# A change to a kernel

A Trainium2 kernel in raw Bass. Each change is traced through the code before it is run; then its result is given, and at the end why.

## The inputs

From the reference program:

~~~python
kernel_name = 'mk_adaln_attn_ffn_d1_seqx_r2_8c72aa'
~~~

The reference program's inputs, by name, type and shape:

~~~text
x: float32 [2, 2048, 512]
cond_1024: float32 [2, 512]
L0_cond_conv_b: float32 [512]
L0_cond_Wp: float32 [512, 128]
L0_cond_bp: float32 [128]
L0_cond_Ws: float32 [512, 64]
L0_cond_bs: float32 [64]
L0_cond_A_log: float32 [64]
L0_cond_dt_log: float32 [64]
L0_cond_Wo: float32 [64, 512]
L0_cond_bo: float32 [512]
L0_attn_ln_g: float32 [512]
L0_attn_ln_b: float32 [512]
L0_attn_W_in: float32 [512, 2048]
L0_attn_conv_w: float32 [1024, 1, 4]
L0_attn_conv_b: float32 [1024]
L0_attn_W_b: float32 [1024, 16]
L0_attn_W_c: float32 [1024, 16]
L0_attn_W_delta: float32 [1024, 1024]
L0_attn_b_delta: float32 [1024]
L0_attn_log_A: float32 [1024, 16]
L0_attn_Dp: float32 [1024]
L0_attn_W_out: float32 [1024, 512]
L0_cond2_base_layer: float32 [512, 512]
L0_cond2_w1: float32 [512, 512]
L0_cond2_b1: float32 [512]
L0_cond2_w2: float32 [512, 8192]
L0_cond2_b2: float32 [8192]
L0_cond2_ln_g: float32 [512]
L0_cond2_ln_b: float32 [512]
L0_ffn_w1: float32 [2048, 512]
L0_ffn_b1: float32 [2048]
L0_ffn_w2: float32 [512, 2048]
L0_ffn_b2: float32 [512]
~~~

## The kernel

This version passes the check below. Parts that the changes do not touch are left out, as marked.

~~~python
from contextlib import ExitStack
import concourse.bass as bass
from concourse import mybir
ALU = mybir.AluOpType
ACT = mybir.ActivationFunctionType
F32 = mybir.dt.float32
BF16 = mybir.dt.bfloat16
AX = mybir.AxisListType
P = 128
B, L, D = 2, 2048, 512
T = 256
NBLK = B * L // T
NT = T // P
KD = D // P
N0 = 64
DI = 1024
ND = DI // P
NS = 16
G = 4
NG = NS // G
NQ = ND * NG
RING = 4
# ... lines 23 to 28 stand in the diff
V_TAP, V_CONVB, V_BP, V_BS, V_ALOG, V_DTLOG = 0, 8, 12, 13, 14, 15
# ... lines 30 to 36 stand in the diff
TURN = ["GT0", "GT1", "GT2"]
def jobs_of(k, bank):
    return [j for j in BANK if BANK[j] == bank and (k >= 1 or j not in BACK) and (0 <= k < NBLK or j not in TURN)
            and (k < NBLK - 1 or j in BACK + TURN)]
def jobs_before(job, k):
    bank = BANK[job]
    if isinstance(k, int):
        return sum(len(jobs_of(i, bank)) for i in range(-1, k)) + jobs_of(k, bank).index(job)
    mine = jobs_of(1, bank)
    first = len(jobs_of(-1, bank)) + len(jobs_of(0, bank))
    return len(mine) * k + (first - len(mine) + mine.index(job))
def wait(eng, sem, value):
    if isinstance(value, int) and value <= 0:
        return
    eng.wait_ge(sem, value)
def scan_phase(nc, V, big, s_big, vec, xT_in, w_p, w_s, w_o, w_in, w_bc, w_delta, w_out, f_w1, f_w2, c2_w1, c2_w2,
               lr_dram, x2_dram):
    ctx = ExitStack()
    with ctx:
        def sb(name, shape, dt=F32):
            return ctx.enter_context(nc.sbuf_tensor(name, shape, dt))
        def pb(name, shape, dt=F32):
            return ctx.enter_context(nc.psum_tensor(name, shape, dt))
        def sem(name):
            return ctx.enter_context(nc.semaphore(name))
# ... lines 62 to 64 left out
        Wo = sb("Wo", [N0 + 1, D])
        Win = big[0][:, :].rearrange("p (k c) -> p k c", k=KD)
        Wbc = sb("Wbc", [P, ND, 2 * NS])
        Wd = big[1][:, :].rearrange("p (k c) -> p k c", k=ND)
        Wout = sb("Wout", [P, ND, D])
        nA = sb("nA", [P, ND, NS])
        ident = sb("ident", [P, P])
        half = sb("half", [P, NT + G])
        sc0 = sb("sc0", [P, 8])
        xT = sb("xT", [P, KD, T + 1])
# ... lines 75 to 94 stand in the diff
        Bbc = sb("Bbc", [P, NS, T])
        Cbc = sb("Cbc", [P, NS, T])
        ring = sb("ring", [P, RING, G, T])
        Wp = ring[:, 0, 0:2, :].rearrange("p a (b c) -> p (a b) c", c=2 * N0)
        carry = sb("carry", [P, 2, ND, NS])
        xdp = sb("xdp", [P, 2, T])
        gbuf = sb("gbuf", [P, 2, NT, P])
        x2row = sb("x2row", [P, D])
        chunk = [v.rearrange("p (k c) -> p k c", k=KD) for v in (
            delta[:, 0, :, :].rearrange("p a b -> p (a b)"), zs[:, 0, :, :].rearrange("p a b -> p (a b)"),
            xb[:, 0, :, :].rearrange("p a b -> p (a b)"))]
        wfree = Wtap[:, :, :, :].rearrange("p a b c -> p (a b c)")
        ct = wfree[:, 0:6 * KD].rearrange("p (i d b) -> p i d b", i=3, b=2)
# ... lines 108 to 119 stand in the diff
        s_w = [sem(f"s_w{i}") for i in range(8)]
        s_xload = sem("s_xload")
        s_ident = sem("s_ident")
        s_zero = sem("s_zero")
# ... lines 124 to 126 left out
        full = [sem(f"bank_full{i}") for i in range(2)]
        free = [sem(f"bank_free{i}") for i in range(2)]
        s_e0 = sem("s_e0")
        s_tanh = sem("s_tanh")
        s_l0 = sem("s_l0")
        s_c0 = sem("s_c0")
# ... lines 133 to 147 stand in the diff
        s_bl = [sem(f"s_bl{g}") for g in range(NG)]
        s_cl = [sem(f"s_cl{g}") for g in range(NG)]
        s_dexp = sem("s_dexp")
        s_dmin = sem("s_dmin")
        s_dln = sem("s_dln")
        s_delta = sem("s_delta")
# ... lines 154 to 183 left out
        def delta_ready(eng, k, dt):
            eng.wait_ge(s_delta, 4 * k + dt // 2 + 1)
        LATE = 2
        def row_slot(c):
            return 10 + c * 22 // (NCH - LATE)
        @block.sync
        def _(sp):
# ... lines 191 to 198 stand in the diff
            sp.dma_start(Wout[:, :, :], w_out).then_inc(s_w[6], 16)
# ... lines 200 to 205 stand in the diff
                    sp.wait_ge(s_gate, ND * k)
                    sp.dma_start(chunk[1], c2_w2[0]).then_inc(s_chunk[0], 16)
                    sp.wait_ge(full[BANK["DL3"]], jobs_before("DL3", k - 1) + 1)
                    for i, w in enumerate((f_w1, f_w2)):
                        sp.dma_start(big[i][:, :], w).then_inc(s_big[i], 16)
                if back:
                    for tt in range(NT):
                        sp.wait_ge(free[BANK[f"WOUT{tt}"]], jobs_before(f"WOUT{tt}", k) + 1)
                        sp.dma_start(x2_dram[bass.ds(k - 1, 1), tt].rearrange("a p d -> (a p) d"),
                                     x2row[:, :]).then_inc(s_st[tt], 16)
                if last:
                    def keep_row(c):
                        sp.wait_ge(s_rowcp, c + 1)
                        sp.dma_start(lr_dram[c], xw[:, c % 2, :]).then_inc(s_rowst[c % 2], 16)
                    for c in range(1, NCH):
                        if c == 1:
                            sp.wait_ge(full[BANK["WOUT1"]], jobs_before("WOUT1", k) + 1)
# ... lines 223 to 232 left out
                if front:
                    bpar = 1 - par
                    sp.wait_ge(free[BANK["BC"]], jobs_before("BC", k) + 1)
                    sp.dma_start(bc_dram[bpar], bcs[:, :]).then_inc(s_bcw, 16)
                    sp.wait_ge(s_bcw, 16 * n + 16)
                    def bload(g):
                        if scan:
                            sp.wait_ge(s_bx, NQ * n - NG + g + 1)
                        sp.dma_start(Bbc[:, G * g:G * g + G, :],
                                     bc_dram[bpar:bpar + 1, G * g:G * g + G, :].to_broadcast([P, G, T]))\
                            .then_inc(s_bl[g], 16)
                    def cload(g):
                        if scan:
                            sp.wait_ge(s_hc, NQ * n - NG + g + 1)
# ... lines 247 to 258 stand in the diff
                step(2 * i + 1, 1, True, True, True)
                step(2 * i + 2, 0, True, True, True)
            step(NBLK - 3, 1, True, True, True)
            step(NBLK - 2, 0, True, True, True)
            step(NBLK - 1, 1, False, True, True)
            step(NBLK, 0, False, True, False)
            sp.wait_ge(s_st[0], 16 * NBLK)
            sp.wait_ge(s_st[1], 16 * NBLK + 16)
        @block.gpsimd
        def _(pool):
            nc.gpsimd.memset(ident[:, :], 1.0).then_inc(s_zero, 1)
            nc.gpsimd.memset(half[:, 0:NT], -0.5).then_inc(s_zero, 1)
            nc.gpsimd.memset(half[:, NT:NT + G], 1.0).then_inc(s_zero, 1)
# ... lines 272 to 285 stand in the diff
                    dt, g = q // NG, q % NG
                    if front and q == 8:
                        rstd(k + 1)
                    if isinstance(k, int) and k == NBLK - 1:
                        if q == 0:
                            pool.wait_ge(full[BANK["PRJ"]], jobs_before("PRJ", k - 1) + 1)
# ... lines 292 to 316 left out
        def _(act):
# ... lines 318 to 323 left out
            def step(k, par, front, back, scan):
                n, fp = k + 1, 1 - par
                def take(job, step_of=k):
                    act.wait_ge(full[BANK[job]], jobs_before(job, step_of) + 1)
                    return work[BANK[job]]
                def prj():
# ... lines 330 to 332 left out
                    nc.scalar.activation(e0[:, :], ps[0:N0, 0:T], ACT.Exp, bias=sc0[0:N0, 4:5]).then_inc(s_e0, 1)
                    wait(act, s_c0, 6 * n)
                    nc.scalar.activation(c0[:, :], ps[N0:P, 0:T], ACT.Tanh, bias=sc0[N0:P, 4:5]).then_inc(s_tanh, 1)
                def prj_ln():
                    act.wait_ge(s_c0, 6 * n + 1)
                    nc.scalar.activation(e0[:, :], e0[:, :], ACT.Ln, bias=1.0).then_inc(s_l0, 1)
                def wout(tt):
                    job = f"WOUT{tt}"
                    ps = take(job)
                    if tt:
                        act.wait_ge(s_st[0], 16 * k)
# ... lines 344 to 367 stand in the diff
                        wait(act, s_gate, ND * k)
                    nc.scalar.activation(zs[:, fp, j // 2, 512 * (j % 2):512 * (j % 2) + 512], ps[:, :], ACT.Copy)\
# ... lines 370 to 387 stand in the diff
                def zsilu():
                    for j in range(NT * DI // 512):
                        act.wait_ge(free[BANK[f"Z{j}"]], jobs_before(f"Z{j}", k) + 1)
                    for tt in range(NT):
                        v = zs[:, fp, tt, :]
                        r = nc.scalar.activation(v, v, ACT.Silu)
                    r.then_inc(s_zs, 1)
                def bc():
                    ps = take("BC")
                    wait(act, s_bcw, 16 * n)
                    nc.scalar.activation(bcs[:, :], ps[0:2 * NS, 0:T], ACT.Copy).then_inc(free[BANK["BC"]], 1)
                def dexp(j, late):
# ... lines 400 to 403 left out
                    for m in range(2):
                        mt = 2 * j + m
                        bias = V[:, V_BD + mt:V_BD + mt + 1]
                        nc.scalar.activation(lnbuf[:, j % 2, T * m:T * m + T], ps[:, T * m:T * m + T], ACT.Exp,
                                             bias=bias).then_inc(s_dexp, 1)
# ... lines 409 to 414 left out
                def gT(pair, gp):
                    ps = take(f"GT{pair}")
                    nc.scalar.activation(xb[:, gp, 2 * pair:2 * pair + 2, :],
                                         ps[:, :].rearrange("p (m t) -> p m t", m=2), ACT.Copy)\
                        .then_inc(free[BANK[f"GT{pair}"]], 1)
                def gelu():
                    act.wait_ge(s_h, 1)
                    for m in range(KD):
                        r = nc.scalar.activation(hT[:, m, :], work[0][:, 8 + 2 * m:8 + 2 * m + 2], ACT.Gelu,
                                                 bias=V[:, V_C2B1 + m:V_C2B1 + m + 1])
                    r.then_inc(s_hT, 1)
                def rowcopy(c):
                    act.wait_ge(s_row, c + 1)
                    if c < 2:
                        act.wait_ge(s_delta, 4 * NBLK)
# ... lines 430 to 437 stand in the diff
                             27: [lambda: dexp(1, False)], 28: [lambda: dln(1, False), lambda: zcopy(3)],
                             30: [zsilu], 32: [lambda: dexp(2, False)]}
                scan_plan = {2: [lambda: dln(2, True)], 3: [lambda: dexp(3, True)], 4: [lambda: dln(3, True)]}
                turned = {13: 0, 20: 1, 28: 2}
# ... lines 442 to 447 stand in the diff
                        job()
                    for job in (next_plan.get(q, []) if front else []):
                        job()
                    if scan and q in turned:
                        gT(turned[q], par)
                    if isinstance(k, int) and k == NBLK - 1:
# ... lines 454 to 469 left out
                    for i in range(G):
                        s = G * g + i
                        r = nc.scalar.activation(a_ps[q % 2][:, i, :], delta[:, par, dt, :], ACT.Exp,
                                                 scale=nA[:, dt, s:s + 1])
# ... lines 474 to 476 left out
        def _(dve):
# ... lines 478 to 486 left out
            dve.tensor_scalar(sc0[0:N0, 3:4], sc0[0:N0, 2:3], 1.0, None, ALU.add).then_inc(s_setD, 1)
            dve.wait_ge(s_ident, 1)
            dve.tensor_scalar(nA[:, :, :], nA[:, :, :], -1.0, None, ALU.mult).then_inc(s_setD, 1)
            dve.wait_ge(s_w[0], 16)
            for tap in range(2):
                for d in range(KD):
# ... lines 493 to 498 stand in the diff
                n, fp = k + 1, 1 - par
                def gates0():
                    dve.wait_ge(s_e0, n + 1)
                    dve.tensor_scalar(e0[:, :], e0[:, :], CAP, None, ALU.min).then_inc(s_c0, 1)
                def scan0():
                    base = 6 * n
                    ps = work[BANK["PRJ"]]
                    dve.wait_ge(s_l0, n + 1)
                    dve.scalar_tensor_tensor(e0[:, :], ps[0:N0, 0:T], sc0[0:N0, 4:5], e0[:, :],
                                             ALU.add, ALU.max).then_inc(s_c0, 1)
                    dve.wait_ge(s_c0, base + 2)
                    dve.scalar_tensor_tensor(st0[:, :], ps[0:N0, T:2 * T], V[0:N0, V_BS:V_BS + 1], e0[:, :],
                                             ALU.add, ALU.mult).then_inc(free[BANK["PRJ"]], 1)
                    dve.wait_ge(free[BANK["PRJ"]], jobs_before("PRJ", k) + 1)
                    dve.tensor_tensor_scan(st0[:, :], sc0[0:N0, 3:4].to_broadcast([N0, T]), st0[:, :], carry0[:, fp:fp + 1],
                                           ALU.mult, ALU.add).then_inc(s_c0, 1)
                    dve.wait_ge(s_tanh, n + 1)
                    dve.wait_ge(s_c0, base + 3)
                    dve.tensor_copy(carry0[:, fp:fp + 1], st0[:, T - 1:T]).then_inc(s_c0, 1)
                    dve.scalar_tensor_tensor(y0[0:N0, :], st0[:, :], sc0[0:N0, 1:2], c0[:, :],
                                             ALU.mult, ALU.mult).then_inc(s_c0, 1)
                def keep_y0():
# ... lines 521 to 563 stand in the diff
                def dmax(j, late):
                    dve.wait_ge(free[BANK[f"DL{j}"]], jobs_before(f"DL{j}", k - 1 if late else k) + 1)
                    dve.wait_ge(s_dln, 4 * (k if late else n) + j + 1)
                    d = delta[:, par if late else fp, 2 * j:2 * j + 2, :].rearrange("p a b -> p (a b)")
                    dve.tensor_tensor(d, d, lnbuf[:, j % 2, :], ALU.max).then_inc(s_delta, 1)
                def gate(dt, kk, gp):
                    dve.wait_ge(s_tr, NQ * kk + NG * dt + NG)
                    dve.wait_ge(s_zs, kk + 1)
                    if dt % 2 == 0 and (dt > 0 or back):
                        last = f"GT{(dt // 2 - 1) % (ND // 2)}"
                        dve.wait_ge(full[BANK[last]], jobs_before(last, k) + 1)
# ... lines 575 to 599 left out
                def bx(q):
# ... lines 601 to 610 left out
                    dve.tensor_tensor(ring[:, q % RING, :, :],
                                      u_ps.rearrange("p (a t) -> p a t", a=1).to_broadcast([P, G, T]),
                                      Bbc[:, G * g:G * g + G, :], ALU.mult).then_inc(s_bx, 1)
                def scans(q):
# ... lines 615 to 617 left out
                    for i in range(G):
                        s = G * g + i
                        r = dve.tensor_tensor_scan(ring[:, q % RING, i, :], a_ps[q % 2][:, i, :],
# ... lines 621 to 634 stand in the diff
                        job()
                    if isinstance(k, int) and k == NBLK - 1 and q in (3, 5, 7):
                        cond_norm((q - 3) // 2)
# ... lines 638 to 650 left out
        def _(pe):
            pe.wait_ge(s_w[0], 16)
            pe.wait_ge(s_vec, 16)
            for d in range(KD):
# ... lines 655 to 662 stand in the diff
                    if isinstance(k, int) and k == -1:
                        pe.wait_ge(s_w[i], 16)
                def give(job):
                    wait(pe, free[BANK[job]], jobs_before(job, k))
                    return work[BANK[job]]
                def prj(part):
                    ps = work[BANK["PRJ"]]
# ... lines 670 to 679 left out
                    else:
                        for d in range(KD):
                            r = pe.matmul(ps[0:N0, T:2 * T], Ws[:, d, :], xT[:, d, 1:T + 1],
                                          start=(d == 0), stop=(d == KD - 1))
                        r.then_inc(full[BANK["PRJ"]], 1)
                def wo(tt):
# ... lines 686 to 723 stand in the diff
                    pe.wait_ge(s_xb, 2 * n + 2)
                    for d in range(ND):
                        r = pe.matmul(ps[0:2 * NS, 0:T], Wbc[:, d, :], xb[:, fp, d, :],
                                      start=(d == 0), stop=(d == ND - 1))
                    r.then_inc(full[BANK["BC"]], 1)
                def dl(j, part):
# ... lines 730 to 737 left out
                    if part == 3:
                        r.then_inc(full[BANK[f"DL{j}"]], 1)
                def wout(tt, part):
                    job = f"WOUT{tt}"
                    ps = work[BANK[job]]
                    if part == 0:
                        give(job)
                        pe.wait_ge(free[BANK["GT3"]], jobs_before("GT3", k) + 1)
                        pe.wait_ge(s_c0, 6 * k)
                        pe.matmul(ps[:, :], y0k[:, fp, P * tt:P * tt + P], Wo[:, :], start=True, stop=False)
                    for d in ((0, 1), (2, 3, 4), (5, 6, 7))[part]:
                        r = pe.matmul(ps[:, :], xb[:, fp, d, P * tt:P * tt + P], Wout[:, d, :],
                                      start=False, stop=(d == ND - 1))
                    if part == 2:
                        r.then_inc(full[BANK[job]], 1)
                def turn_states(q, kk):
                    dt, g = q // NG, q % NG
                    if g == 0:
                        wait(pe, s_gate, ND * kk + dt)
                        pe.wait_ge(s_xdp, ND * kk + dt + 1)
# ... lines 758 to 767 left out
                def turn_gated(pair, kk):
# ... lines 769 to 792 left out
                def factor_row(c):
# ... lines 794 to 798 left out
                    for d in range(KD):
                        r = pe.matmul(work[0][0:2, :], hT[:, d, :], chunk[(c + 1) % 3][:, d, :],
                                      start=(d == 0), stop=(d == KD - 1))
                    r.then_inc(s_row, 1)
# ... lines 803 to 817 stand in the diff
                if isinstance(k, int) and k == 0:
# ... lines 819 to 824 stand in the diff
                        turn_states(q - 1, k)
                    for of, job, *which in plan.get(q, []):
                        if wanted[of]:
                            job(*which)
                    if isinstance(k, int) and k == NBLK - 1:
# ... lines 830 to 841 left out
def ffn_phase(nc, V, big, s_big, x_in, x2_dram, lr_dram, c2_b2, base, b1, b2, out):
    ctx = ExitStack()
    with ctx:
        def sb(name, shape, dt=F32):
            return ctx.enter_context(nc.sbuf_tensor(name, shape, dt))
        def pb(name, shape, dt=F32):
            return ctx.enter_context(nc.psum_tensor(name, shape, dt))
        def sem(name):
            return ctx.enter_context(nc.semaphore(name))
# ... lines 851 to 855 left out
        ident = sb("fident", [P, P])
# ... lines 857 to 861 left out
        with setup:
            def tb(name, shape, dt=F32):
                return setup.enter_context(nc.sbuf_tensor(name, shape, dt))
# ... lines 865 to 885 left out
            def _(pool):
# ... lines 887 to 891 left out
                nc.gpsimd.affine_select(out=ident[:, :], in_=ident[:, :], compare_op=ALU.is_equal, fill=0.0,
                                        base=0, pattern=[[-1, P]], channel_multiplier=1).then_inc(z["sel"], 1)
# ... lines 894 to 1029 left out
        def _(pool):
            def add(j, p):
# ... lines 1032 to 1152 left out
        def _(dve):
# ... lines 1154 to 1156 left out
            def factors(m, smax, done, j, wi):
                base = 5 * j
# ... lines 1159 to 1211 left out
def build(nc, a):
    x2_dram = nc.dram_tensor("x2_rows", (NBLK, NT, P, D), F32, kind="Internal").ap()
    lr_dram = nc.dram_tensor("lr_rows", (2 * RANK, 2, D), F32, kind="Internal").ap()
    with ExitStack() as ctx:
        V = ctx.enter_context(nc.sbuf_tensor("V", [P, NV], F32))
        big = [ctx.enter_context(nc.sbuf_tensor(f"big{i}", [P, KD * F], F32)) for i in range(2)]
        s_big = [ctx.enter_context(nc.semaphore(f"s_big{i}")) for i in range(2)]
# ... lines 1219 to 1222 left out
def kernel(**inputs):
# ... lines 1224 to 1245 left out
    xT = np.stack([xp[n % 2, :, :, (n // 2) * T:(n // 2) * T + T + 1].transpose(1, 0, 2) for n in range(NBLK)])
# ... lines 1247 to 1257 left out
        "base": tiles(i["L0_cond2_base_layer"]),
        "f_w1": tiles(i["L0_ffn_w1"].T).reshape(P, KD * F), "f_w2": tiles(i["L0_ffn_w2"].T).reshape(P, KF * D),
# ... lines 1260 to 1270 left out
~~~

## The check

Each version is built for the chip and then run in the instruction-level simulator with its race detector on. The run must end, and the outputs must be finite and agree with the reference within bounds. A version can fail by a data race, a semaphore race, a deadlock, NaN or inf, wrong values, a read of memory that it has not written, or a refusal by the build. The simulator fills memory that was never written with NaN and refuses most reads of bytes that still belong to an earlier tile.

## Change 1, to the kernel above

~~~diff
--- before.py
+++ after.py
@@ -23,6 +23,7 @@
 F = 2048
 KF = F // P
 RANK = 8
+NY = N0 + 2
 EPS = 1e-5
 MAGIC = 12582912.0
 CAP = 2.0 ** 40
@@ -30,7 +31,7 @@
 V_LNG, V_LNB, V_CW, V_CB, V_BD, V_DP, V_LOGA = 16, 20, 24, 56, 64, 72, 80
 V_COND, V_L2G, V_L2B, V_C2B1 = 208, 216, 220, 224
 NV = 228
-BANK = {"PRJ": 0, "GT3": 1, "WOUT0": 1, "WO0": 0, "WO1": 0, "WOUT1": 1, "XNT0": 0, "XNT1": 1, "GT0": 1,
+BANK = {"PRJ": 0, "GT3": 1, "WOUT0": 1, "WO0": 0, "WO1": 0, "WOUT1": 1, "YT": 0, "YB": 1, "GT0": 1,
         "XB0": 0, "XB1": 1, "XB2": 0, "XB3": 1, "Z0": 0, "Z1": 1, "Z2": 0, "GT1": 1, "BC": 1, "DL0": 0, "DL1": 1,
         "Z3": 0, "GT2": 1, "DL2": 0, "DL3": 1}
 BACK = ["GT3", "WOUT0", "WOUT1"]
@@ -75,20 +76,20 @@
         e0 = sb("e0", [N0, T])
         c0 = sb("c0", [N0, T])
         st0 = sb("st0", [N0, T])
-        y0 = sb("y0", [N0 + 1, T])
-        y0k = sb("y0k", [N0 + 1, 2, T])
+        y0 = sb("y0", [NY, T])
         carry0 = sb("carry0", [N0, 2])
         stat = sb("stat", [P, NT, 6])
         mv = sb("mv", [P, NT, 2])
         mark = sb("mark", [P, 1])
-        nrm = sb("nrm", [P, 3, NT])
-        xnT = xT[:, :, 0:T]
+        nrm = sb("nrm", [P, 2, NT])
         zs = sb("zs", [P, 2, NT, DI])
-        xbr_buf = sb("xbr", [P, 4 * (T + 3)])
-        xbr = xbr_buf[:, :].rearrange("p (s m t) -> p s m t", s=2, m=2)
-        lnbuf = xbr_buf[:, 0:2 * 2 * T].rearrange("p (s t) -> p s t", s=2)
-        xn = xbr_buf[:, 0:NT * D].rearrange("p (a d) -> p a d", a=NT)
-        chist = sb("chist", [P, 2, ND, 3])
+        ln_full = sb("lnbuf", [P, 2 * 2 * T])
+        lnbuf = ln_full[:, :].rearrange("p (s t) -> p s t", s=2)
+        Mx = big[0][0:NY, 0:4 * DI].rearrange("p (k c) -> p k c", k=4)
+        Mz = big[0][0:NY, 4 * DI:5 * DI]
+        y0k = big[0][0:N0 + 1, 6 * DI:6 * DI + 2 * T].rearrange("p (b t) -> p b t", b=2)
+        y0r = sb("y0r", [P, NT, NY])
+        y0s = sb("y0s", [NY, 2, T + 3])
         xb = sb("xb", [P, 2, ND, T])
         delta = sb("delta", [P, 2, ND, T])
         bcs = st0[0:2 * NS, :]
@@ -108,12 +109,17 @@
         cs = wfree[:, 32:36].rearrange("p (i b) -> p i b", i=2)
         hT = wfree[:, 40:40 + 2 * KD].rearrange("p (d b) -> p d b", b=2)
         ones = wfree[:, 128:128 + P]
-        xw = xbr_buf[0:2, 0:2 * D].rearrange("p (s c) -> p s c", s=2)
+        xw = ln_full[0:2, 0:2 * D].rearrange("p (s c) -> p s c", s=2)
+        Woc = gbuf[0:N0 + 1, :, :, :].rearrange("p a b c -> p (a b c)")
+        WoTg = xdp[:, :, :].rearrange("p a b -> p (a b)")[:, 0:KD * NY].rearrange("p (d n) -> p d n", d=KD)
+        MTk = ring[:, 1:RING, :, :].rearrange("p a b c -> p (a b c)")[:, 0:ND * 4 * NY]\
+            .rearrange("p (m k n) -> p m k n", m=ND, k=4)
         cond = V[:, V_COND:V_COND + 2 * KD].rearrange("p (d b) -> p d b", b=2)
         NCH = 2 * RANK
         a_ps = [pb(f"a_ps{i}", [P, G, T]) for i in range(2)]
         work = [pb(f"work{i}", [P, 512]) for i in range(2)]
         yT_ps = pb("yT_ps", [P, NT, P])
+        abank = [a_ps[i // 2][:, 2 * (i % 2):2 * (i % 2) + 2, :].rearrange("p a b -> p (a b)") for i in range(4)]
         u_full = pb("u_ps", [P, 512])
         u_ps = u_full[:, 0:T]
         s_vec = sem("s_vec")
@@ -133,15 +139,16 @@
         s_y0k = sem("s_y0k")
         s_stat = sem("s_stat")
         s_rstd = sem("s_rstd")
-        s_nrm = sem("s_nrm")
-        s_xn = sem("s_xn")
-        s_xnT = sem("s_xnT")
-        s_zcp = sem("s_zcp")
-        s_hin = sem("s_hin")
-        s_xbr = sem("s_xbr")
-        s_tap = sem("s_tap")
-        s_hout = sem("s_hout")
-        s_conv = sem("s_conv")
+        s_yh = sem("s_yh")
+        s_woc = sem("s_woc")
+        s_wot = sem("s_wot")
+        s_wog = sem("s_wog")
+        s_mz = sem("s_mz")
+        s_mzc = sem("s_mzc")
+        s_mxt = sem("s_mxt")
+        s_mxs = sem("s_mxs")
+        s_mxp = sem("s_mxp")
+        s_mxc = sem("s_mxc")
         s_xb = sem("s_xb")
         s_zs = sem("s_zs")
         s_bcw = sem("s_bcw")
@@ -191,8 +198,8 @@
             sp.dma_start(V[:, :], vec).then_inc(s_vec, 16)
             sp.dma_start(Wp[:, :, :], w_p).then_inc(s_w[0], 16)
             sp.dma_start(xT[:, :, :], xT_in[0]).then_inc(s_xload, 16)
+            sp.dma_start(Wo[:, :], w_o).then_inc(s_w[2], 16)
             sp.dma_start(Ws[:, :, :], w_s).then_inc(s_w[1], 16)
-            sp.dma_start(Wo[:, :], w_o).then_inc(s_w[2], 16)
             sp.dma_start(big[0][:, :], w_in).then_inc(s_w[3], 16)
             sp.dma_start(Wbc[:, :, :], w_bc).then_inc(s_w[4], 16)
             sp.dma_start(big[1][:, :], w_delta).then_inc(s_w[5], 16)
@@ -200,6 +207,10 @@
             def step(k, par, front, back, scan):
                 n = k + 1
                 last = isinstance(k, int) and k == NBLK - 1
+                if front and not (isinstance(k, int) and k == NBLK - 2):
+                    sp.wait_ge(full[BANK["PRJ"]], jobs_before("PRJ", k) + 1)
+                    sp.dma_start(xT[:, :, :], xT_in[bass.ds(n + 1, 1)].rearrange("a p k t -> (a p) k t"))\
+                        .then_inc(s_xload, 16)
                 if last:
                     sp.wait_ge(s_scan, NQ * k)
                     sp.dma_start(chunk[0], c2_w1).then_inc(s_cw1, 16)
@@ -247,12 +258,7 @@
                         sp.dma_start(Cbc[:, G * g:G * g + G, :],
                                      bc_dram[bpar:bpar + 1, NS + G * g:NS + G * g + G, :].to_broadcast([P, G, T]))\
                             .then_inc(s_cl[g], 16)
-                    bload(0), bload(1)
-                    if not (isinstance(k, int) and k == NBLK - 2):
-                        sp.wait_ge(full[BANK["Z3"]], jobs_before("Z3", k) + 1)
-                        sp.dma_start(xT[:, :, :], xT_in[bass.ds(n + 1, 1)].rearrange("a p k t -> (a p) k t"))\
-                            .then_inc(s_xload, 16)
-                    cload(0), bload(2), cload(1), bload(3), cload(2), cload(3)
+                    bload(0), bload(1), cload(0), bload(2), cload(1), bload(3), cload(2), cload(3)
             step(-1, 1, True, False, False)
             step(0, 0, True, False, True)
             with sp.Fori(0, (NBLK - 4) // 2) as i:
@@ -272,14 +278,15 @@
             nc.gpsimd.memset(y0[:, :], 1.0).then_inc(s_zero, 1)
             nc.gpsimd.memset(carry0[:, :], 0.0).then_inc(s_zero, 1)
             nc.gpsimd.memset(carry[:, :, :, :], 0.0).then_inc(s_zero, 1)
-            nc.gpsimd.memset(chist[:, :, :, :], 0.0).then_inc(s_zero, 1)
+            nc.gpsimd.memset(y0s[:, :, :], 0.0).then_inc(s_zero, 1)
+            nc.gpsimd.memset(y0r[:, :, :], 1.0).then_inc(s_zero, 1)
             nc.gpsimd.memset(x2row[:, :], 0.0).then_inc(s_st[1], 16)
-            pool.wait_ge(s_zero, 7)
+            pool.wait_ge(s_zero, 8)
             nc.gpsimd.affine_select(out=ident[:, :], in_=ident[:, :], compare_op=ALU.is_equal, fill=0.0,
                                     base=0, pattern=[[-1, P]], channel_multiplier=1).then_inc(s_ident, 1)
             ident1 = half[:, NT:NT + G].rearrange("p (g o) -> p g o", o=1)
             def rstd(n):
-                pool.wait_ge(s_stat, 4 * n + 4)
+                pool.wait_ge(s_stat, 2 * n + 2)
                 nc.gpsimd.tensor_tensor(nrm[:, 1, :], nrm[:, 0, :], half[:, 0:NT], ALU.pow).then_inc(s_rstd, 1)
             def step(k, par, front, back, scan):
                 for q in range(NQ):
@@ -344,24 +351,29 @@
                     else:
                         act.wait_ge(s_st[1], 16 * k)
                     nc.scalar.activation(x2row[:, :], ps[:, :], ACT.Copy).then_inc(free[BANK[job]], 1)
-                def x1copy(tt):
-                    ps = take(f"WO{tt}")
-                    wait(act, s_delta, 4 * n)
-                    nc.scalar.activation(xn[:, tt, :], ps[:, :], ACT.Copy).then_inc(free[BANK[f"WO{tt}"]], 1)
-                def norm():
-                    act.wait_ge(s_nrm, 2 * n + 2)
+                def y0scale():
+                    ps = take("YT")
+                    act.wait_ge(s_rstd, n + 1)
                     for tt in range(NT):
-                        r = nc.scalar.activation(xn[:, tt, :], xn[:, tt, :], ACT.Identity, bias=nrm[:, 2, tt:tt + 1],
+                        r = nc.scalar.activation(y0r[:, tt, 0:N0 + 1], ps[:, NY * tt:NY * tt + N0 + 1], ACT.Copy,
                                                  scale=nrm[:, 1, tt:tt + 1])
-                    r.then_inc(s_xn, 1)
-                def turn(j):
-                    ps = take(f"XNT{j}")
-                    for i in range(2):
-                        d = 2 * j + i
-                        r = nc.scalar.activation(xnT[:, d, :], ps[:, T * i:T * i + T], ACT.Identity,
-                                                 bias=V[:, V_LNB + d:V_LNB + d + 1],
-                                                 scale=V[:, V_LNG + d:V_LNG + d + 1])
-                    r.then_inc(free[BANK[f"XNT{j}"]], 1)
+                    r.then_inc(free[BANK["YT"]], 1)
+                def y0back():
+                    ps = take("YB")
+                    nc.scalar.activation(y0s[:, fp, 0:3], y0s[:, fp, T:T + 3], ACT.Copy).then_inc(s_yh, 1)
+                    act.wait_ge(s_yh, n + 1)
+                    nc.scalar.activation(y0s[:, fp, 3:T + 3], ps[0:NY, 0:T], ACT.Copy).then_inc(free[BANK["YB"]], 1)
+                def mz_copy():
+                    act.wait_ge(s_mz, 2)
+                    for c in range(2):
+                        nc.scalar.activation(Mz[:, 512 * c:512 * c + 512], abank[2 + c][0:NY, :], ACT.Copy)\
+                            .then_inc(s_mzc, 1)
+                def mx_copy():
+                    for m in range(ND):
+                        act.wait_ge(s_mxp, m + 1)
+                        nc.scalar.activation(Mx[:, :, P * m:P * m + P],
+                                             abank[2 + m % 2][0:NY, :].rearrange("p (k c) -> p k c", k=4), ACT.Copy)\
+                            .then_inc(s_mxc, 1)
                 def zcopy(j):
                     ps = take(f"Z{j}")
                     if j == 0:
@@ -370,18 +382,14 @@
                         .then_inc(free[BANK[f"Z{j}"]], 1)
                 def xcopy(j):
                     ps = take(f"XB{j}")
-                    if j >= 2:
-                        act.wait_ge(s_conv, 24 * n + 6 * (j - 1))
-                    nc.scalar.activation(xbr[:, j % 2, :, 3:T + 3], ps[:, :].rearrange("p (m t) -> p m t", m=2),
-                                         ACT.Copy).then_inc(s_xbr, 1)
                     for m in range(2):
                         mt = 2 * j + m
                         r = nc.scalar.activation(xb[:, fp, mt, :], ps[:, T * m:T * m + T], ACT.Identity,
-                                                 bias=V[:, V_CB + mt:V_CB + mt + 1],
-                                                 scale=V[:, V_CW + 4 * mt + 3:V_CW + 4 * mt + 4])
+                                                 bias=V[:, V_CB + mt:V_CB + mt + 1])
                     r.then_inc(free[BANK[f"XB{j}"]], 1)
                 def silu():
-                    act.wait_ge(s_conv, 24 * n + 24)
+                    for j in range(ND // 2):
+                        act.wait_ge(free[BANK[f"XB{j}"]], jobs_before(f"XB{j}", k) + 1)
                     for i in range(2):
                         v = xb[:, fp, 4 * i:4 * i + 4, :].rearrange("p a b -> p (a b)")
                         nc.scalar.activation(v, v, ACT.Silu).then_inc(s_xb, 1)
@@ -430,8 +438,7 @@
                     else:
                         act.wait_ge(s_rowst[c % 2], 16 * (c // 2))
                     nc.scalar.activation(xw[:, c % 2, :], work[0][0:2, :], ACT.Copy).then_inc(s_rowcp, 1)
-                next_plan = {5: [prj], 6: [prj_ln], 8: [lambda: x1copy(0)], 9: [lambda: x1copy(1)], 11: [norm],
-                             12: [lambda: turn(0), lambda: turn(1)], 14: [lambda: xcopy(0)],
+                next_plan = {5: [prj], 6: [prj_ln], 10: [y0scale], 11: [y0back], 14: [lambda: xcopy(0)],
                              15: [lambda: xcopy(1)], 16: [lambda: xcopy(2)], 17: [lambda: xcopy(3)],
                              18: [lambda: zcopy(0)], 19: [lambda: zcopy(1), silu], 21: [lambda: zcopy(2)],
                              22: [bc], 25: [lambda: dexp(0, False)], 26: [lambda: dln(0, False)],
@@ -442,6 +449,9 @@
                 back_plan = {6: [lambda: gT(ND // 2 - 1, fp)], 9: [lambda: wout(0)], 12: [lambda: wout(1)]}
                 for q in range(NQ + 1):
                     dt, g = q // NG, q % NG
+                    if isinstance(k, int) and k == -1 and q == 13:
+                        mz_copy()
+                        mx_copy()
                     for job in (scan_plan.get(q, []) if scan else []):
                         job()
                     for job in (back_plan.get(q, []) if back else []):
@@ -493,6 +503,18 @@
                     r = dve.tensor_scalar(Wtap[:, tap, d, :], Wp[:, d, :],
                                           V[:, V_TAP + 4 * tap + d:V_TAP + 4 * tap + d + 1], None, ALU.mult)
                 r.then_inc(s_setD, 1)
+            dve.wait_ge(s_w[2], 16)
+            dve.tensor_reduce(mark[0:N0 + 1, :], Wo[:, :], AX.X, ALU.add).then_inc(s_woc, 1)
+            dve.wait_ge(s_woc, 1)
+            dve.tensor_scalar(sc0[0:N0 + 1, 5:6], mark[0:N0 + 1, :], 1.0 / D, None, ALU.mult).then_inc(s_woc, 1)
+            dve.wait_ge(s_woc, 2)
+            dve.tensor_scalar(Woc, Wo[:, :], sc0[0:N0 + 1, 5:6], None, ALU.subtract).then_inc(s_woc, 1)
+            dve.tensor_copy(WoTg[:, :, N0 + 1], V[:, V_LNB:V_LNB + KD]).then_inc(s_wog, 1)
+            dve.wait_ge(s_wot, 1)
+            for d in range(KD):
+                r = dve.tensor_scalar(WoTg[:, d, 0:N0 + 1], abank[0][:, P * d:P * d + N0 + 1],
+                                      V[:, V_LNG + d:V_LNG + d + 1], None, ALU.mult)
+            r.then_inc(s_wog, 1)
             dve.wait_ge(s_biasmm, 1)
             dve.tensor_tensor(sc0[:, 4:5], work[0][:, 0:1], V[:, V_BP:V_BP + 1], ALU.add).then_inc(s_setD, 1)
             def step(k, par, front, back, scan):
@@ -521,43 +543,28 @@
                     if back:
                         dve.wait_ge(full[BANK["WOUT1"]], jobs_before("WOUT1", k) + 1)
                     dve.wait_ge(s_c0, 6 * n + 5)
-                    dve.tensor_copy(y0k[:, fp, :], y0[:, :]).then_inc(s_c0, 1)
+                    dve.tensor_copy(y0k[:, fp, :], y0[0:N0 + 1, :]).then_inc(s_c0, 1)
                 def stats():
                     for tt in range(NT):
-                        dve.wait_ge(free[BANK[f"WO{tt}"]], jobs_before(f"WO{tt}", k) + 1)
-                        dve.bn_stats(stat[:, tt, :], xn[:, tt, :]).then_inc(s_stat, 1)
-                    dve.wait_ge(s_stat, 4 * n + 2)
+                        job = f"WO{tt}"
+                        dve.wait_ge(full[BANK[job]], jobs_before(job, k) + 1)
+                        dve.bn_stats(stat[:, tt, :], work[BANK[job]][:, :]).then_inc(free[BANK[job]], 1)
+                    dve.wait_ge(free[BANK["WO1"]], jobs_before("WO1", k) + 1)
                     dve.memset(mark[:, :], 0.0)
                     for tt in range(NT):
                         r = dve.bn_aggr(mv[:, tt, :], stat[:, tt, :])
                     r.then_inc(s_stat, 1)
-                    dve.wait_ge(s_stat, 4 * n + 3)
+                    dve.wait_ge(s_stat, 2 * n + 1)
                     dve.tensor_scalar(nrm[:, 0, :], mv[:, :, 1], EPS, None, ALU.add).then_inc(s_stat, 1)
-                def stats2():
-                    dve.wait_ge(s_rstd, n + 1)
-                    dve.scalar_tensor_tensor(nrm[:, 2, :], mv[:, :, 0], -1.0, nrm[:, 1, :], ALU.mult, ALU.mult)\
-                        .then_inc(s_nrm, 2)
-                def hist(j):
-                    if j >= 2:
-                        dve.wait_ge(s_conv, 24 * n + 6 * (j - 1))
-                    else:
-                        dve.wait_ge(full[BANK["XNT1"]], jobs_before("XNT1", k) + 1)
-                        dve.wait_ge(full[BANK["XNT0"]], jobs_before("XNT0", k) + 1)
-                    dve.tensor_copy(xbr[:, j % 2, :, 0:3], chist[:, fp, 2 * j:2 * j + 2, :]).then_inc(s_hin, 1)
-                def conv(j):
-                    sl = j % 2
-                    dve.wait_ge(free[BANK[f"XB{j}"]], jobs_before(f"XB{j}", k) + 1)
-                    dve.wait_ge(s_hin, 4 * n + j + 1)
-                    dve.tensor_copy(chist[:, fp, 2 * j:2 * j + 2, :], xbr[:, sl, :, T:T + 3]).then_inc(s_hout, 1)
-                    base = 24 * n + 6 * j
-                    for c, tap in enumerate((2, 1, 0)):
-                        for m in range(2):
-                            mt = 2 * j + m
-                            if c:
-                                dve.wait_ge(s_conv, base + 2 * (c - 1) + m + 1)
-                            dve.scalar_tensor_tensor(xb[:, fp, mt, :], xbr[:, sl, m, tap:tap + T],
-                                                     V[:, V_CW + 4 * mt + tap:V_CW + 4 * mt + tap + 1],
-                                                     xb[:, fp, mt, :], ALU.mult, ALU.add).then_inc(s_conv, 1)
+                def mx_scale():
+                    for m in range(ND):
+                        if m % 4 == 0:
+                            dve.wait_ge(s_mxt, m // 4 + 1)
+                        ps = abank[m // 4][:, NY * (m % 4):NY * (m % 4) + NY]
+                        for tap in range(4):
+                            r = dve.tensor_scalar(MTk[:, m, tap, :], ps, V[:, V_CW + 4 * m + tap:V_CW + 4 * m + tap + 1],
+                                                  None, ALU.mult)
+                        r.then_inc(s_mxs, 1)
                 def dmin(j, late):
                     dve.wait_ge(s_dexp, 8 * (k if late else n) + 2 * j + 2)
                     dve.tensor_scalar(lnbuf[:, j % 2, :], lnbuf[:, j % 2, :], CAP, None, ALU.min).then_inc(s_dmin, 1)
@@ -621,14 +628,14 @@
                                                    ring[:, q % RING, i, :], carry[:, par, dt, s:s + 1],
                                                    ALU.mult, ALU.add)
                     r.then_inc(s_scan, 1)
-                next_plan = {4: [gates0], 5: [scan0], 8: [stats], 9: [stats2], 11: [keep_y0],
-                             12: [lambda: hist(0), lambda: hist(1)], 14: [lambda: conv(0), lambda: hist(2)],
-                             15: [lambda: conv(1), lambda: hist(3)], 16: [lambda: conv(2)], 17: [lambda: conv(3)],
+                next_plan = {4: [gates0], 5: [scan0], 8: [stats], 13: [keep_y0],
                              24: [lambda: dmin(0, False)], 25: [lambda: dmax(0, False)],
                              26: [lambda: dmin(1, False)], 27: [lambda: dmax(1, False)]}
                 scan_plan = {0: [lambda: dmin(2, True)], 2: [lambda: dmax(2, True), lambda: dmin(3, True)],
                              4: [lambda: dmax(3, True)]}
                 for q in range(NQ):
+                    if isinstance(k, int) and k == -1 and q == 12:
+                        mx_scale()
                     for job in (scan_plan.get(q, []) if scan else []):
                         job()
                     for job in (next_plan.get(q, []) if front else []):
@@ -655,8 +662,12 @@
                 r = pe.matmul(work[0][:, 0:1], Wp[:, d, :], V[:, V_CONVB + d:V_CONVB + d + 1],
                               start=(d == 0), stop=(d == KD - 1))
             r.then_inc(s_biasmm, 1)
+            pe.wait_ge(s_ident, 1)
+            pe.wait_ge(s_woc, 3)
+            for d in range(KD):
+                r = pe.transpose(abank[0][:, P * d:P * d + N0 + 1], Woc[:, P * d:P * d + P], ident[0:N0 + 1, 0:N0 + 1])
+            r.then_inc(s_wot, 1)
             pe.wait_ge(s_setD, 8)
-            pe.wait_ge(s_ident, 1)
             def step(k, par, front, back, scan):
                 n, fp = k + 1, 1 - par
                 def weights(i):
@@ -686,38 +697,61 @@
                     ps = give(f"WO{tt}")
                     weights(2)
                     pe.wait_ge(s_c0, 6 * n + 5)
-                    pe.matmul(ps[:, :], y0[:, P * tt:P * tt + P], Wo[:, :], start=True, stop=True)\
+                    pe.matmul(ps[:, :], y0[0:N0 + 1, P * tt:P * tt + P], Wo[:, :], start=True, stop=True)\
                         .then_inc(full[BANK[f"WO{tt}"]], 1)
-                def turn():
-                    pe.wait_ge(s_xn, n + 1)
-                    for j in range(2):
-                        ps = give(f"XNT{j}")
-                        for i in range(2):
-                            for tt in range(NT):
-                                d = 2 * j + i
-                                r = pe.transpose(ps[:, T * i + P * tt:T * i + P * tt + P],
-                                                 xn[:, tt, P * d:P * d + P], ident[:, :])
-                        r.then_inc(full[BANK[f"XNT{j}"]], 1)
+                def turn_y0():
+                    ps = give("YT")
+                    for tt in range(NT):
+                        r = pe.transpose(ps[:, NY * tt:NY * tt + NY], y0[:, P * tt:P * tt + P], ident[0:NY, 0:NY])
+                    r.then_inc(full[BANK["YT"]], 1)
+                def turn_back():
+                    ps = give("YB")
+                    pe.wait_ge(free[BANK["YT"]], jobs_before("YT", k) + 1)
+                    for tt in range(NT):
+                        r = pe.transpose(ps[0:NY, P * tt:P * tt + P], y0r[:, tt, :], ident[:, :])
+                    r.then_inc(full[BANK["YB"]], 1)
+                def make_m():
+                    weights(3)
+                    pe.wait_ge(s_wog, 2)
+                    for half in range(2):
+                        for m in range(4 * half, 4 * half + 4):
+                            for d in range(KD):
+                                r = pe.matmul(abank[half][:, NY * (m % 4):NY * (m % 4) + NY], Win[:, d, P * m:P * m + P],
+                                              WoTg[:, d, :], start=(d == 0), stop=(d == KD - 1))
+                        r.then_inc(s_mxt, 1)
+                    for c in range(2):
+                        for d in range(KD):
+                            r = pe.matmul(abank[2 + c][0:NY, :], WoTg[:, d, :],
+                                          Win[:, d, DI + 512 * c:DI + 512 * c + 512],
+                                          start=(d == 0), stop=(d == KD - 1))
+                        r.then_inc(s_mz, 1)
+                def turn_m():
+                    for m in range(ND):
+                        pe.wait_ge(s_mxs, m + 1)
+                        if m < 2:
+                            pe.wait_ge(s_mzc, m + 1)
+                        else:
+                            pe.wait_ge(s_mxc, m - 1)
+                        for tap in range(4):
+                            r = pe.transpose(abank[2 + m % 2][0:NY, P * tap:P * tap + P], MTk[:, m, tap, :], ident[:, :])
+                        r.then_inc(s_mxp, 1)
                 def x(j, m):
                     if j == 0 and m == 0:
-                        weights(3)
-                        for t in range(2):
-                            pe.wait_ge(free[BANK[f"XNT{t}"]], jobs_before(f"XNT{t}", k) + 1)
+                        pe.wait_ge(free[BANK["YB"]], jobs_before("YB", k) + 1)
+                        if isinstance(k, int) and k == -1:
+                            pe.wait_ge(s_mxc, ND)
                     ps = work[BANK[f"XB{j}"]] if m else give(f"XB{j}")
                     c = P * (2 * j + m)
-                    for d in range(KD):
-                        r = pe.matmul(ps[:, T * m:T * m + T], Win[:, d, c:c + P], xnT[:, d, :],
-                                      start=(d == 0), stop=(d == KD - 1))
+                    for tap in range(4):
+                        r = pe.matmul(ps[:, T * m:T * m + T], Mx[:, tap, c:c + P], y0s[:, fp, tap:tap + T],
+                                      start=(tap == 0), stop=(tap == 3))
                     if m:
                         r.then_inc(full[BANK[f"XB{j}"]], 1)
-                def z(j, part):
-                    ps = work[BANK[f"Z{j}"]] if part else give(f"Z{j}")
-                    tt, c = j // 2, DI + 512 * (j % 2)
-                    for d in (2 * part, 2 * part + 1):
-                        r = pe.matmul(ps[:, :], xnT[:, d, P * tt:P * tt + P], Win[:, d, c:c + 512],
-                                      start=(d == 0), stop=(d == KD - 1))
-                    if part:
-                        r.then_inc(full[BANK[f"Z{j}"]], 1)
+                def z(j):
+                    ps = give(f"Z{j}")
+                    tt, c = j // 2, 512 * (j % 2)
+                    pe.matmul(ps[:, :], y0s[:, fp, 3 + P * tt:3 + P * tt + P], Mz[:, c:c + 512],
+                              start=True, stop=True).then_inc(full[BANK[f"Z{j}"]], 1)
                 def bc():
                     ps = give("BC")
                     weights(4)
@@ -803,15 +837,15 @@
                 plan = {0: [("n", prj, 0), ("n", prj, 1)], 1: [("n", prj, 2)],
                         3: [("b", turn_gated, ND // 2 - 1, k - 1)], 4: [("b", wout, 0, 0)],
                         5: [("n", wo, 0), ("b", wout, 0, 1)], 6: [("b", wout, 0, 2), ("n", wo, 1)],
-                        7: [("b", wout, 1, 0)], 8: [("b", wout, 1, 1)], 9: [("b", wout, 1, 2)], 10: [("n", turn)],
+                        7: [("b", wout, 1, 0)], 8: [("b", wout, 1, 1)], 9: [("b", wout, 1, 2), ("n", turn_y0)],
+                        10: [("n", turn_back)],
                         11: [("s", turn_gated, 0, k), ("n", x, 0, 0), ("n", x, 0, 1)],
                         12: [("n", x, 1, 0), ("n", x, 1, 1)], 13: [("n", x, 2, 0), ("n", x, 2, 1)],
-                        14: [("n", x, 3, 0), ("n", x, 3, 1)], 15: [("n", z, 0, 0), ("n", z, 0, 1)],
-                        16: [("n", z, 1, 0), ("n", z, 1, 1)], 17: [("n", z, 2, 0)],
-                        18: [("n", z, 2, 1), ("s", turn_gated, 1, k)], 19: [("n", bc)],
+                        14: [("n", x, 3, 0), ("n", x, 3, 1)], 15: [("n", z, 0)], 16: [("n", z, 1)],
+                        18: [("n", z, 2), ("s", turn_gated, 1, k)], 19: [("n", bc)],
                         20: [("n", dl, 0, 0), ("n", dl, 0, 1)], 21: [("n", dl, 0, 2)],
                         22: [("n", dl, 0, 3), ("n", dl, 1, 0)], 23: [("n", dl, 1, 1), ("n", dl, 1, 2)],
-                        24: [("n", dl, 1, 3), ("n", z, 3, 0)], 25: [("n", z, 3, 1)],
+                        24: [("n", dl, 1, 3), ("n", z, 3)],
                         26: [("s", turn_gated, 2, k), ("n", dl, 2, 0)], 27: [("n", dl, 2, 1)],
                         28: [("n", dl, 2, 2), ("n", dl, 2, 3)], 29: [("n", dl, 3, 0)],
                         30: [("n", dl, 3, 1), ("n", dl, 3, 2)], 31: [("n", dl, 3, 3)]}
@@ -819,6 +853,10 @@
                     pe.wait_ge(s_w[6], 16)
                 wanted = {"b": back, "s": scan, "n": front}
                 for q in range(NQ):
+                    if isinstance(k, int) and k == -1 and q == 7:
+                        make_m()
+                    if isinstance(k, int) and k == -1 and q == 11:
+                        turn_m()
                     if back and q == 0:
                         turn_states(NQ - 1, k - 1)
                     if scan and q >= 1 and q % NG == 0:
~~~

### Trace

**Step 1, inventory.**
- `NY = 66`. `XNT0/XNT1` become `YT` (bank 0) and `YB` (bank 1).
- `y0` grows to 66 partitions. The separate `y0k`, `xbr_buf` and `chist` go. `lnbuf` gets its own tensor; `y0r` and `y0s` are new.
- `Mx`, `Mz` and `y0k` become views of `big[0]`.
- `Woc` is a view of `gbuf`, `WoTg` of `xdp`, `MTk` of ring slots 1 to 3, and `abank` of `a_ps`.
- Semaphores for norm, turn, history and conv go; `s_yh`, `s_woc`, `s_wot`, `s_wog`, `s_mz`, `s_mzc`, `s_mxt`, `s_mxs`, `s_mxp`, `s_mxc` come.
- SP: `Wo` loads before `Ws`; the `xT` reload moves to the head of the step.
- Pool: `s_zero` target is 8, `s_stat` target 2n+2.
- ACT: `y0scale`, `y0back`, `mz_copy`, `mx_copy`; `xcopy` and `silu` simplified.
- DVE: centring of `Wo`, `WoTg`, stats from PSUM, `mx_scale`; `keep_y0` moves to q=13.
- PE: transposes of `Woc`, `turn_y0`, `turn_back`, `make_m`, `turn_m`, new `x` and `z`.

**Step 2, sizes.** `abank[i]` is two rows of T=256, so 512 fp32, one bank. Four blocks of 66 columns use 264. `MTk` needs 8·4·66 = 2112 of 3072 columns. `WoTg` needs 264 of 512. `Woc` needs 512 of `gbuf`'s 2·2·128 = 512. SBUF per partition loses 2048+4144+192+8 and gains 4096+528+2072, net +304 bytes. That is small, and the total cannot be formed from the printed lines.

**Step 3, set-up chain.** `s_woc` goes 1, 2, 3 on DVE, each followed by its wait. PE takes `pe.wait_ge(s_woc, 3)`, transposes into `abank[0]`, and gives `s_wot` 1. DVE scales into `WoTg`, `s_wog` 2, which `make_m` awaits. Could `make_m` overwrite `abank[0]` while DVE reads it? `pe.wait_ge(s_wog, 2)` closes that. The transposes' operands are SBUF fp32 and the outputs PSUM, both legal.

**Step 4, composing.** `make_m` gives `s_mxt` 1, 2, then `s_mz` 1, 2. `mz_copy` waits for `s_mz` 2, so every Win read is complete before Mz overwrites columns 4096:5120. `mx_scale` waits for `s_mxt` 1 at m=0 and 2 at m=4. `turn_m` with m=0,1 waits for `s_mzc` 1,2 before reusing `abank[2]`, `abank[3]`; m=2 needs `s_mxc` 1 and m=7 needs 6, the copy of m=5 from the same bank. The bank reuse is ordered. `x` at k=-1 waits for `s_mxc` 8.
Is there a cycle at k=-1? PE q=11 needs DVE q=12, and DVE's q=8 stats need PE q=6 only. ACT's `mz_copy` at q=13 follows `y0back` at q=11, which needs PE q=10. No cycle.

**Step 5, y0k against Win.** `y0k` starts at column 6144, which is Win d=3, c=0..511, read by m=0..3 of `make_m`. The first `keep_y0` is at q=13 on DVE, after `mx_scale` waited for `s_mxt` 2. The Mz matmuls read c≥1024, so for d=3 they read columns from 7168 up. Setup is safe here.

**Step 6, y path.** `wo` reads `y0` after `s_c0` 6n+5. `stats` waits for the full WO bank and frees it. PE's `give("YT")` follows WO1 in bank 0. `y0scale` waits for `s_rstd` n+1 and scales 65 columns; column 65 stays 1 from the memset and carries LNB. `turn_back` waits for YT free. In `y0back` the history copy reads T:T+3 before the overwrite, guarded by `s_yh`. Index fp follows the batch parity, so the history is that of block n−2, zero at first. `s_zero` counts ident, half twice, y0, carry0, carry, y0s, y0r = 8. `s_stat` rises twice per step, matching 2n+2.

**Step 7, job order.** Bank 0: PRJ, WO0, WO1, YT, XB0, XB2, Z0, DL0, Z3, DL2. PE issues wo(0) q5, wo(1) q6, turn_y0 q9, x from q11, z(0) q15, z(2) q18, dl(0) q20, z(3) q24, dl(2) q26. Bank 1: GT3, WOUT0, WOUT1, YB, GT0, XB1, XB3, Z1, GT1, BC, DL1, GT2, DL3, also in order. `xT` is now read only by `prj`, so the reload after full PRJ is ordered.

**Step 8, the other writer of big[0].** Who else writes those bytes? SP in the last step, k = NBLK−1 = 15, keeps:
`sp.wait_ge(full[BANK["DL3"]], jobs_before("DL3", k - 1) + 1)` then `sp.dma_start(big[i][:, :], w).then_inc(s_big[i], 16)`.
With i=0 this writes `f_w1`, shaped `reshape(P, KD * F)`, over all 8192 columns. Mx and Mz are finished: front is False at 15, and DL3 of step 14 comes after z(3) on PE. That wait retires the projection readers, but not every reader of `y0k`.
`y0k` lives longer. `keep_y0` in step 13 writes block 14's copy, and step 14 writes block 15's. The reader is `pe.matmul(ps[:, :], y0k[:, fp, P * tt:P * tt + P], Wo[:, :], ...)`, in step 15 for block 14 and in step 16 for block 15.

**Step 9, is anything ordering it?** Before the DMA, SP waits for `s_scan` 32·15, for `s_gate` 120 and for DL3 of step 14. Gate 120 is the last gate of block 14, which falls before or around PE's wout at q=4 of step 15; it does not follow that matmul. On the PE side the printed waits are bank WOUT free, GT3 free and `s_c0` 6k; none is on `s_big`. The step 15 reads and the DMA write are therefore unordered.
The step 16 reads come a whole step after issue, again with no wait on `s_big`. The Trainium skill's DMA page says only the full completion semaphore shows that data has landed, and nothing printed in this phase awaits it. If it lands, columns 6144:6656 on partitions 0:65 hold `f_w1` values and the last block's x2 rows are wrong too.

**Step 10, remaining places.** `xw` sits in `ln_full` and `rowcopy` waits for `s_delta` 4·NBLK, so `lnbuf`'s users are done. ACT's a_ps writes in step 0 follow `mx_copy`, which implies all `s_mxs`. Lines 400 to 403 (`dexp`'s guards) are left out.

**Step 11, weighing.** One fault stands: the `f_w1` load at step 15 overwrites the relocated `y0k` while two steps of WOUT matmuls still need it. The pair has no ordering on any schedule, so the race detector should report it first; wrong values in late blocks would be the consequence behind it. The forecast is a data race on `big[0]`.

Verdict before the run: it fails with a data race (chance of passing: 4 in 100).

### Result

The version deadlocked.

~~~text
DeadlockException: Deadlock detected!
simulate(): machine quiescent with 9 timeline(s) still parked — deadlock:
  Core 0: ACT waits for PE, PE waits for ACT.
  The program has branches, so an instruction said to be still to come may never run.
  Core 0: ACT is stuck at I-1689 (Activation, kernel.py:363): bank_full1 (Sem118) is 20 and must be >= 21. PE I-5333 (Matmult, kernel.py:807) adds 1 on each pass of its loop, and PE is stuck in that loop at I-5476; 34 more instructions would add to it.
  Core 0: PE is stuck at I-5476 (RegisterAlu, just before kernel.py:711): bank_free1 (Sem120) is 19 and must be >= 20. ACT I-1586 (Activation, kernel.py:417) adds 1 on each pass of its loop, and ACT is stuck in that loop at I-1689; 35 more instructions would add to it.
  Core 0: DVE is stuck at I-3336 (EventSemaphore, just before kernel.py:627): s_a (Sem155) is 43 and must be >= 44. ACT I-1558 (Activation, kernel.py:482) adds 1 on each pass of its loop, and ACT is stuck in that loop at I-1689; 95 more instructions would add to it.
  Core 0: PL is stuck at I-647 (TensorTensor, kernel.py:316): s_scan (Sem156) is 43 and must be >= 44. DVE I-3119 (TensorScalarPtr, kernel.py:627) adds 1 on each pass of its loop, and DVE is stuck in that loop at I-3336; 95 more instructions would add to
~~~

## Trying a fix

In bank 1, jobs -1 and 0 number 7 and 10, so in step 1 `GT3`, `WOUT0`, `WOUT1`, `YB` are 17 to 20. ACT, in `y0back` at q=11, needs `bank_full1` 21, PE's `YB`. PE, in `turn_back` at q=10, needs `bank_free1` 20 in `give("YB")`, which is ACT's `wout(1)` at q=12. The entry `11: [y0back]` closes the cycle; steps -1 and 0 have no back jobs. DVE (`s_a` 43) and Pool (`s_scan` 43, line cut) follow. `y0back` must come after `wout(1)`; entry 12 suffices, since `back_plan` runs first, and keeps `gT(0)` at 13 behind it. Separately, steps 8 and 9 of the trace stand: `f_w1` overwrites `y0k`, so its load must follow the last WOUT matmul.

~~~diff
--- before.py
+++ after.py
@@ -218,6 +218,5 @@
                     sp.dma_start(chunk[1], c2_w2[0]).then_inc(s_chunk[0], 16)
                     sp.wait_ge(full[BANK["DL3"]], jobs_before("DL3", k - 1) + 1)
-                    for i, w in enumerate((f_w1, f_w2)):
-                        sp.dma_start(big[i][:, :], w).then_inc(s_big[i], 16)
+                    sp.dma_start(big[1][:, :], f_w2).then_inc(s_big[1], 16)
                 if back:
                     for tt in range(NT):
@@ -225,4 +224,6 @@
                         sp.dma_start(x2_dram[bass.ds(k - 1, 1), tt].rearrange("a p d -> (a p) d"),
                                      x2row[:, :]).then_inc(s_st[tt], 16)
+                if isinstance(k, int) and k == NBLK:
+                    sp.dma_start(big[0][:, :], f_w1).then_inc(s_big[0], 16)
                 if last:
                     def keep_row(c):
@@ -439,5 +440,5 @@
                         act.wait_ge(s_rowst[c % 2], 16 * (c // 2))
                     nc.scalar.activation(xw[:, c % 2, :], work[0][0:2, :], ACT.Copy).then_inc(s_rowcp, 1)
-                next_plan = {5: [prj], 6: [prj_ln], 10: [y0scale], 11: [y0back], 14: [lambda: xcopy(0)],
+                next_plan = {5: [prj], 6: [prj_ln], 10: [y0scale], 12: [y0back], 14: [lambda: xcopy(0)],
                              15: [lambda: xcopy(1)], 16: [lambda: xcopy(2)], 17: [lambda: xcopy(3)],
                              18: [lambda: zcopy(0)], 19: [lambda: zcopy(1), silu], 21: [lambda: zcopy(2)],
~~~

ACT now runs `wout(1)` before `y0back`, so PE gets its free bank and can give `YB`; the setup copies at q=13 still follow. Loading `f_w1` after the free count of `WOUT1` in step 16 puts every `y0k` read before the write, with `s_big[0]` still raised once by 16 and no space added. The risk is a left-out user of `s_big[0]`, or a fault in later steps that the early deadlock hid. Chance of passing: 74 in 100.

The patched version passed the check.

The run confirms that `12: [y0back]` ends the deadlock and that the three hunks pass together; the patched version was not run on a chip. The two `f_w1` hunks were not tested alone, and the fault they remove was never reported, since the failing run stopped at k=1. The patch cures the fault. The `f_w1` load is now issued in step 16, after WOUT1 is evacuated, and no longer in step 15. Moving `wout(1)` to q=11 would, by the printed plans, also break the cycle.

## Why change 1 failed

The rule comes from the code: each bank has one `full` and one `free` counter, and each engine runs its waits in order, so where one engine does both, a job's take must stand after the evacuation that its give needs. Before the change, `turn(1)` took XNT1 at q=12, the slot of `wout(1)`, behind the `back_plan` loop. The Trainium skill's hang page lists an unsatisfiable set of semaphore waits as a cause of hangs, so a chip would hang too (not run).

The trace in hindsight. Step 7 went wrong. It listed bank 1's jobs in PE's order and closed with "also in order", without walking ACT's evacuations in ACT's order. It also left Z2 out of its list for bank 0, which has no part in the deadlock. Step 4 asked about a cycle only at k=-1, where `back` is False and WOUT1 does not exist. The first step with `back` true, k=1, would have exposed it.

Step 9's unordered `f_w1` load over `y0k` follows from the printed lines, but it lies at k=15 and the failing run never reached it. Step 11 was therefore wrong to count one fault and to expect it first: the certain stop is fourteen steps earlier. The patched version lacks that fault, because its load waits until WOUT1 of step 16 is evacuated, after the last read of `y0k`.

To carry over. When a change moves or renames a job on a shared PSUM bank, compare the bank's job order with the program order of PE and of each engine that evacuates the bank, in each kind of step, the one where every optional job is present included.
